# A change to a kernel

A Trainium2 kernel in raw Bass. Each change is traced through the code before it is run; then its result is given, and at the end why.

## The inputs

The reference program's inputs, by name, type and shape:

~~~text
L0_attn_X: float32 [8, 512, 128]
L0_attn_W_KQV: float32 [384, 128]
L0_attn_W_O: float32 [128, 128]
L0_ffn_norm_scale: float32 [128]
L0_ffn_gate_w: float32 [128, 8]
L0_ffn_gate_b: float32 [8]
L0_ffn_mlp1_w: float32 [8, 128, 512]
L0_ffn_mlp1_b: float32 [8, 512]
L0_ffn_mlp2_w: float32 [8, 256, 128]
L0_ffn_mlp2_b: float32 [8, 128]
~~~

## The kernel

This version passes the check below. Parts that the changes do not touch are left out, as marked.

~~~python
from contextlib import ExitStack
import numpy as np
import concourse.bass as bass
from concourse import mybir
F32 = mybir.dt.float32
BF16 = mybir.dt.bfloat16
I32 = mybir.dt.int32
U32 = mybir.dt.uint32
ALU = mybir.AluOpType
ACT = mybir.ActivationFunctionType
AX = mybir.AxisListType
P = 128
B, S, D = 8, 512, 128
H, DH = 16, 8
E, I = 8, 256
NQ = S // P
NT = B * NQ
HG = 4
NG = H // HG
HALF = H // 2
VC = 16
LIMIT, ALPHA, EPS, THETA = 7.0, 1.702, 1e-5, 10000.0
MASKED = -1e30
K_PART = (0, 0, 0, 1, 1, 2)
Q_PART = (0, 1, 2, 0, 1, 0)
MROW = 96
PT_AT = (0, 640, 1024, 512)
PT_COLS = 1280
UNITS = 5
STEPS = UNITS * H // 2
W1_AT, W2_AT, B2_AT, B1_AT = 0, 2 * I, 2 * I + 2 * D, 2 * I + 2 * D + D // 2
W_COLS = B1_AT + 8
GLU_B, LIN_LO, LIN_HI, LIN_B = (B1_AT + 2 * n for n in range(4))
NF = (B * S * 2) // P + E
XBUF, FBUF, WBUF = 3, 3, 3
MASKED_BY_PE = (0, 6, 7)
SELECTS = 3
def every_512(head):
    return bass.AP(tensor=head.tensor, offset=head.offset, ap=[head.ap[0], [512, 3], [1, P]])
def timeline():
    at = {i: [[] for _ in range(STEPS)] for i in range(-2, B + 2)}
    def put(i, k, name, which):
        at[i + k // STEPS][k % STEPS].append((name, which))
    for b in range(B):
        i = b - 2
# ... lines 46 to 58 left out
            put(b - 1, k + 2, "mout", (b, f))
            put(b - 1, k + 4, "min", (b, f))
        put(b, 5, "xv", b)
        put(b, 7, "V", b)
        for j in range(H // 2):
            if b not in MASKED_BY_PE:
                put(b, 5 * j + 5, "sel", (b, j))
        for g in range(NG):
            for kt in range(NQ):
                put(b, 10 * g + 12 + kt, "pv", (b, g, kt))
            put(b, 10 * g + 16, "oc", (b, g))
            put(b, 10 * g + 18, "OT", (b, g))
        put(b, 50, "AT", b)
        put(b, 52, "WO", b)
    put(-2, 5, "logits", 0)
    put(-2, 6, "rank", 0)
    put(-2, 6, "route", 0)
    put(-2, 8, "wload", 0)
    put(-2, 13, "rowt", 0)
    put(-2, 14, "e2", 0)
    put(-2, 15, "weigh", 0)
    put(-2, 20, "bias", 0)
    put(-1, 30, "bload", 0)
    for n in range(2 * NT):
        put(-1 if n < SCATTER_FIRST else 0, n if n < SCATTER_FIRST else (n - SCATTER_FIRST), "scatter", n)
    for n in range(NF + 2):
        i, k = 1 + n // SLOTS, (n % SLOTS) * STEPS // SLOTS
        if n < NF:
            put(i, k - 3, "xload", n)
            put(i, k - 1, "wcopy", n)
            put(i, k + 2, "H", n)
            put(i, k + 3, "tanh", n)
            put(i, k + 4, "glu", n)
        put(i, k, "F", n)
        if n >= 2:
            put(i, k + 1, "yout", n)
    for c in range(B):
        i, k = (6, 10 * c) if c < 4 else (7, 9 * (c - 4))
        for r in range(2 * NQ):
            put(i, k + r, "gather", (c, r))
        put(i, k + 8, "cload", c)
        for m, d in enumerate((9, 10, 11, 12, 14)):
            put(i, k + d, "mix", (c, m))
        put(i, k + 13, "mtanh", c)
        late = (8 - i) * STEPS + 13 if c == B - 1 else k + 8
        put(i, late, "sload", c)
        late = late + 1 if c == B - 1 else k + 15
        put(i, late, "mix", (c, 5))
        put(i, late + 1, "mix", (c, 6))
        put(i, late + 2, "out", c)
    return at
SLOTS = 15
SCATTER_FIRST = 28
TIMELINE = timeline()
RING = ("Q", "V", "F", "H", "OT", "mT", "AT", "WO")
MIX = 7
def ordinals():
    nth, count, ring = {}, {}, []
    for i, steps in TIMELINE.items():
        for step in steps:
            for name, which in step:
                count[name] = count.get(name, 0) + 1
                nth[name, which] = count[name]
                if name in RING:
                    ring.append((name, which))
    return nth, ring
NTH, RING_USERS = ordinals()
RING_AT = {user: n for n, user in enumerate(RING_USERS)}
def steps():
    for i, ks in TIMELINE.items():
        for k, events in enumerate(ks):
            yield i, k, events
def atleast(eng, sem, n):
    if n > 0:
        eng.wait_ge(sem, n)
def build(nc, x_h, wq_h, wv_h, wo_h, cos_h, sin_h, scale_h, gate_w_h, gate_b_h, w1_h, b1_h, w2_h, b2_h, out_h):
    ctx = ExitStack()
    with ctx:
        def sb(name, shape, dt=F32):
            return ctx.enter_context(nc.sbuf_tensor(name, shape, dt))
        def sem(name):
            return ctx.enter_context(nc.semaphore(name))
        weights = sb("weights", [P, E, W_COLS])
        chosen = sb("chosen", [P, WBUF, W_COLS])
        w1, b1 = weights[:, :, W1_AT:W1_AT + 2 * I], weights[:, :, B1_AT:B1_AT + 4]
        b2 = weights[:, :, B2_AT:B1_AT].bitcast(BF16)
# ... lines 145 to 158 left out
        slot = sb("slot", [P, FBUF, 2 * P])
        glu, lin, tanh_g = (sb(n, [P, 2, I]) for n in ("glu", "lin", "tanh_g"))
        hid = lin
        rowmax = sb("rowmax", [P, NQ, H])
        msplit = sb("msplit", [P, 2, NQ, 3, HALF], BF16)
# ... lines 164 to 179 left out
        bank = ctx.enter_context(nc.psum_tensor("bank", [P, 8, 512], F32))
        ST_BANK, S_BANK, PV_BANK, RING_BANK = (0, 1), (2, 3), 4, (5, 6, 7)
        LOGIT_BANK, RANK_BANK = S_BANK
        X_AT, Y_AT = slice(0, P), slice(P, 2 * P)
        NE = NT * E
        lg, oh1, oh2, sc1, sc2, posb = (t[:, n, :] for t in (glu, lin, tanh_g) for n in range(2))
        tot, inc, cmpj = (actsT[:, 0:NE], actsT[:, NE:2 * NE], acts[:, 0:NE])
        cbf = acts[:, NE:NE + NE // 2].bitcast(BF16)
        small = chosen[:, 0, :]
        desc, jot, onef, v1, v2, nte, cn, e2, p1, idf = (small[:, NT * n:NT * (n + 1)] for n in range(10))
        desc = desc[:, 0:E]
        tio = small[:, NT * 10:NT * 10 + NF]
        ecmp = chosen[:, 1, 0:NF * E]
        esum, start8 = o_sb[:, 0:NF], o_sb[:, P:P + E]
        xnT = probs[:, 0, :, :].rearrange("p a b -> p (a b)")
        zero = probs[:, 1, 0:2, :].rearrange("p a b -> p (a b)")[:, 0:NF * D // 4]
        def cbuf(n):
            return xall[:, NQ * n:NQ * (n + 1), :]
        y_in = [[cbuf(0), cbuf(1)], [cbuf(2), cbuf(3)]]
        x_c, xn_c, s_c, t_c = cbuf(4), cbuf(5), cbuf(6), cbuf(7)
        def dram(name, shape, dt=F32):
            return nc.dram_tensor(name, shape, dt).ap()
        xnT_d = dram("xnT_d", (P, B * S))
        xn_d = dram("xn_d", (B * S, D))
        s_d = dram("s_d", (B * S, D))
        sorted_d = dram("sorted_d", (NF * P, D))
        y_d = dram("y_d", (NF * P, D))
        parts_d = dram("parts_d", (2, 2, 3, DH, H * S), BF16)
        m_d = dram("m_d", (2, 3, HALF * S), BF16)
        b2_d = dram("b2_d", (3, E * D), BF16)
        small_in, big_in = sem("small_in"), sem("big_in")
        ident_made, consts_made, stacks_made = sem("ident_made"), sem("consts_made"), sem("stacks_made")
        zeroed, zero_rows, xn_out, xnT_out, bias_out, bias_in = (sem(n) for n in (
            "zeroed", "zero_rows", "xn_out", "xnT_out", "bias_out", "bias_in"))
        scattered, routed, rows_scaled, weights_made, weights_chosen = (sem(n) for n in (
            "scattered", "routed", "rows_scaled", "weights_made", "weights_chosen"))
        x_in = [sem(f"x_in{n}") for n in range(B)]
        r_dve, sq_done, xnT_copied, e2_done = sem("r_dve"), sem("sq_done"), sem("xnT_copied"), sem("e2_done")
        xnT_ready, logits_ready, ranks_ready = sem("xnT_ready"), sem("logits_ready"), sem("ranks_ready")
        rows_ready = sem("rows_ready")
        st_ready, exp_done, s_ready, max_done = (sem(n) for n in ("st_ready", "exp_done", "s_ready", "max_done"))
        selected, pv_done, o_copied, acts_done = (sem(n) for n in ("selected", "pv_done", "o_copied", "acts_done"))
        recip_done, pv_zeroed = sem("recip_done"), sem("pv_zeroed")
        split_done, m_written = sem("split_done"), [sem(f"m_written{n}") for n in range(2)]
        m_in = [sem(f"m_in{n}") for n in range(2)]
        stack_in = [[sem(f"stack{par}_in{half}") for half in range(2)] for par in range(2)]
        xq_in, xv_in = sem("xq_in"), sem("xv_in")
        roped, qk_sum, hi_done, rest_done, mid_done, low_done, parts_out = (sem(n) for n in (
            "roped", "qk_sum", "hi_done", "rest_done", "mid_done", "low_done", "parts_out"))
        ready = {n: sem(f"{n}_ready") for n in RING}
        mT_copied, v_copied, aT_copied, s_copied, s_out = (sem(n) for n in (
            "mT_copied", "v_copied", "aT_copied", "s_copied", "s_out"))
        xs_in = [sem(f"xs_in{n}") for n in range(XBUF)]
        y_out = [sem(f"y_out{n}") for n in range(FBUF)]
        slot_copied, halves_read, tanh_done, prod_done, hid_done = (sem(n) for n in (
            "slot_copied", "halves_read", "tanh_done", "prod_done", "hid_done"))
        c_in, s_in, mix_step, mix_tanh, out_done = (sem(n) for n in ("c_in", "s_in", "mix_step", "mix_tanh", "out_done"))
        gathered = [sem("gathered0"), sem("gathered1")]
        reader = {"Q": (roped, 1), "V": (v_copied, 1), "F": (slot_copied, 1), "H": (halves_read, 2),
                  "OT": (acts_done, 1), "mT": (mT_copied, 1), "AT": (aT_copied, 1), "WO": (s_copied, 1)}
        def ring_bank(user):
            return bank[:, RING_BANK[RING_AT[user] % 3], :]
        def st_units(b, k):
            return b * STEPS + k + 1
        block = ctx.enter_context(nc.Block())
        @block.sync
        def _(sp):
            x_rows = x_h.rearrange("(b t p) d -> b p t d", p=P, t=NQ)
            xn_rows = xn_d.rearrange("(b t p) d -> b p t d", p=P, t=NQ)
            s_rows = s_d.rearrange("(b t p) d -> b p t d", p=P, t=NQ)
            out_rows = out_h.rearrange("(b t p) d -> b p t d", p=P, t=NQ)
            for b in range(B):
                sp.dma_start(xall[:, NQ * b:NQ * (b + 1), :], x_rows[b]).then_inc(x_in[b], 16)
            for dst, src in ((wq[:, :], wq_h), (scale[:, :], scale_h), (gate[:, :], gate_w_h), (cos[:, :], cos_h),
                             (sin[:, :], sin_h),
                             (gate_b[:, :], gate_b_h.partition_broadcast(P).rearrange("p a e -> p (a e)")),
                             (wv[:, :], wv_h), (wo[:, :], wo_h), (b1, b1_h.rearrange("p (e n) -> p e n", e=E)), (b2_raw[:, :], b2_h)):
                sp.dma_start(dst, src).then_inc(small_in, 16)
            for b in range(B):
                sp.wait_ge(rows_ready, NQ * (b + 1))
                sp.dma_start(xn_rows[b], xall[:, NQ * b:NQ * (b + 1), :]).then_inc(xn_out, 16)
            for b in range(B):
                sp.wait_ge(xnT_copied, b + 1)
                sp.dma_start(xnT_d[:, b * S:(b + 1) * S], xnT[:, b * S:(b + 1) * S]).then_inc(xnT_out, 16)
            sp.wait_ge(zeroed, 1)
            z_d = sorted_d.rearrange("(p q r) d -> q p (r d)", p=P, q=4)
            for q in range(4):
                sp.dma_start(z_d[q], zero).then_inc(zero_rows, 16)
            for i, k, events in steps():
                for name, a in events:
# ... lines 270 to 277 left out
                    elif name == "mout":
                        b, f = a
                        sp.wait_ge(mT_copied, NTH["mT", a])
                        atleast(sp, m_in[f], 16 * b)
                        sp.dma_start(m_d[f].rearrange("c (h q) -> (c h) q", h=HALF), mT[:, f, :]).then_inc(m_written[f], 16)
                    elif name == "min":
# ... lines 284 to 288 left out
                    elif name == "parts":
                        sp.wait_ge(low_done, NTH["low", a])
                        for half in range(2):
                            atleast(sp, stack_in[a % 2][half], STACK_LOADS * 16 * (a // 2))
                        sp.dma_start(parts_d[a % 2].rearrange("a c d (h q) -> (d h) (a c) q", h=H),
                                     parts[:, :, :, :].rearrange("p a c q -> p (a c) q")).then_inc(parts_out, 16)
# ... lines 295 to 318 left out
                    elif name == "xload":
                        if a == 0:
                            sp.wait_ge(scattered, 16 * 2 * NT)
                        atleast(sp, ready["F"], a - XBUF + 1)
                        sp.dma_start(xs[:, a % XBUF, :], sorted_d[a * P:(a + 1) * P, :]).then_inc(xs_in[a % XBUF], 16)
                    elif name == "yout":
                        sp.wait_ge(slot_copied, a + 1)
                        sp.dma_start(y_d[(a - 2) * P:(a - 1) * P, :], slot[:, a % FBUF, Y_AT]).then_inc(y_out[a % FBUF], 16)
                    elif name == "WO":
                        sp.wait_ge(s_copied, a + 1)
                        sp.dma_start(s_rows[a], s_sb[:, :].rearrange("p (t d) -> p t d", t=NQ)).then_inc(s_out, 16)
                    elif name == "cload":
                        atleast(sp, mix_step, MIX * a)
                        sp.dma_start(x_c, x_rows[a]).then_inc(c_in, 16)
                        sp.dma_start(xn_c, xn_rows[a]).then_inc(c_in, 16)
                    elif name == "sload":
                        atleast(sp, mix_step, MIX * a)
                        sp.wait_ge(s_out, 16 * (a + 1))
                        sp.dma_start(s_c, s_rows[a]).then_inc(s_in, 16)
# ... lines 338 to 342 left out
            for s in range(FBUF):
                sp.wait_ge(y_out[s], 16 * NF // FBUF)
        @block.gpsimd
        def _(pool):
            n_made = [0]
            def made(ins):
                n_made[0] += 1
                ins.then_inc(consts_made, 1)
                return n_made[0]
            nc.gpsimd.memset(ident[:, :], 0.0).then_inc(ident_made, 1)
            pool.wait_ge(ident_made, 1)
            nc.gpsimd.affine_select(out=ident[:, :], in_=ident[:, :], compare_op=ALU.not_equal, fill=1.0,
                                    base=0, pattern=[[-1, P]], channel_multiplier=1).then_inc(ident_made, 1)
            nc.gpsimd.memset(zero, 0.0).then_inc(zeroed, 1)
            made(nc.gpsimd.memset(mask2[:, :, :], 0.0))
            made(nc.gpsimd.memset(ltri[:, :], 1.0))
            made(nc.gpsimd.memset(onesb[:, :], 1.0))
            b = made(nc.gpsimd.memset(ones3[:, :], 0.0))
            pool.wait_ge(consts_made, b)
            b = made(nc.gpsimd.memset(ones3[0:3, :], 1.0))
            pool.wait_ge(consts_made, b)
            made(nc.gpsimd.affine_select(out=mask2[:, :, :], in_=mask2[:, :, :], compare_op=ALU.is_ge, fill=MASKED,
                                         base=0, pattern=[[0, 2], [-1, P]], channel_multiplier=1))
            made(nc.gpsimd.affine_select(out=ltri[:, :], in_=ltri[:, :], compare_op=ALU.is_gt, fill=0.0,
                                         base=0, pattern=[[1, P]], channel_multiplier=-1))
            pool.wait_ge(ident_made, 2)
            made(nc.gpsimd.tensor_copy(identb[:, :], ident[:, :]))
            made(nc.gpsimd.iota(desc, pattern=[[-1, E]], base=E, channel_multiplier=0, allow_small_or_imprecise_dtypes=True))
            made(nc.gpsimd.iota(jot, pattern=[[P, NT]], base=0, channel_multiplier=0, allow_small_or_imprecise_dtypes=True))
            made(nc.gpsimd.iota(tio, pattern=[[1, NF]], base=0, channel_multiplier=0, allow_small_or_imprecise_dtypes=True))
            made(nc.gpsimd.memset(onef, 1.0))
            assert n_made[0] == CONSTS
            for n, t in enumerate(ks + qs):
                nc.gpsimd.memset(t[:, :, :].bitcast(F32), 0.0).then_inc(stacks_made, 1)
            nc.gpsimd.memset(vs[:, :, :, :], 0.0).then_inc(stacks_made, 1)
            nc.gpsimd.memset(weights[:, :, B2_AT:B1_AT], 0.0).then_inc(stacks_made, 1)
            pool.wait_ge(stacks_made, 6)
            for t in ks:
                nc.gpsimd.memset(t[MROW:P, :, :], 1.0).then_inc(stacks_made, 1)
            pool.wait_ge(stacks_made, 8)
            nc.gpsimd.memset(vs[:, :, :, DH:DH + 1], 1.0).then_inc(stacks_made, 1)
            assert STACK_SETS == 9
            for i, k, events in steps():
                for name, a in events:
                    if name == "sel":
                        b, j = a
                        pool.wait_ge(exp_done, st_units(b, UNITS * (j + 1) - 1))
                        h0 = 2 * j % HG
                        heads = probs[:, j // 2 % 2, h0:h0 + 2, :]
                        for blk in (every_512(heads[:, 0, :]), every_512(heads[:, 1, :]), heads[:, :, PT_AT[1]:PT_AT[1] + P]):
                            nc.gpsimd.affine_select(out=blk, in_=blk, compare_op=ALU.is_ge, fill=0.0, base=0,
                                                    pattern=[[0, blk.shape[1]], [1, P]],
                                                    channel_multiplier=-1).then_inc(selected, 1)
                    elif name == "sum":
                        pool.wait_ge(roped, NTH["Q", (a, 3)])
                        nc.gpsimd.tensor_tensor(qk[:, :, :], qk[:, :, :], qk_sin[:, :, :], ALU.add).then_inc(qk_sum, 1)
                    elif name == "rest":
                        pool.wait_ge(hi_done, NTH["hi", a])
                        nc.gpsimd.tensor_tensor(qk[:, :, :], qk[:, :, :], parts[:, :, 0, :], ALU.subtract).then_inc(rest_done, 1)
                    elif name == "low":
                        pool.wait_ge(mid_done, NTH["mid", a])
                        nc.gpsimd.tensor_tensor(parts[:, :, 2, :], qk[:, :, :], parts[:, :, 1, :], ALU.subtract).then_inc(low_done, 1)
                    elif name == "scatter":
                        if a == 0:
                            pool.wait_ge(routed, 1)
                            pool.wait_ge(rows_scaled, NT)
                            pool.wait_ge(zero_rows, 64)
                        s, t = a % 2, a // 2
                        nc.gpsimd.indirect_dma_start(
                            out=sorted_d, out_offset=bass.IndirectOffsetOnAxis(ap=index[:, s, t:t + 1], axis=0),
                            in_=xall[:, t, :], in_offset=None).then_inc(scattered, 16)
                    elif name == "gather":
                        c, r = a
                        if c == 0 and r == 0:
                            pool.wait_ge(scattered, 16 * 2 * NT)
                            for s in range(FBUF):
                                pool.wait_ge(y_out[s], 16 * NF // FBUF)
                        if r == 0 and c >= 2:
                            pool.wait_ge(mix_step, MIX * (c - 1))
                        s, t = r // NQ, r % NQ
                        nc.gpsimd.indirect_dma_start(
                            out=y_in[c % 2][s][:, t, :], out_offset=None, in_=y_d,
                            in_offset=bass.IndirectOffsetOnAxis(ap=index[:, s, NQ * c + t:NQ * c + t + 1], axis=0)
                            ).then_inc(gathered[c % 2], 16)
        @block.scalar
        def _(act):
            act.wait_ge(r_dve, R_VAR)
            nc.scalar.activation(sq[:, :], va[:, :], ACT.Sqrt).then_inc(sq_done, 1)
            for b in range(B):
                act.wait_ge(xnT_ready, b + 1)
                nc.scalar.copy(xnT[:, b * S:(b + 1) * S], bank[:, b % 4, :]).then_inc(xnT_copied, 1)
                if b == 3:
                    act.wait_ge(r_dve, R_MS)
                    nc.scalar.activation(sq[:, :], va[:, :], ACT.Sqrt).then_inc(sq_done, 1)
            def exponentials(b, k):
# ... lines 438 to 454 left out
            for i, k, events in steps():
                if 0 <= i < B:
                    exponentials(i, k)
                for name, a in events:
                    if name == "oc":
                        b, g = a
                        act.wait_ge(pv_done, NTH["pv", (b, g, NQ - 1)])
                        atleast(act, ready["OT"], NTH["oc", a] - 1)
                        nc.scalar.copy(o_sb[:, :], bank[:, PV_BANK, :]).then_inc(o_copied, 1)
                    elif name == "V":
# ... lines 465 to 471 left out
                    elif name == "mT":
                        b, f = a
                        act.wait_ge(ready["mT"], NTH["mT", a])
                        atleast(act, m_written[f], 16 * b)
                        nc.scalar.copy(mT[:, f, :], ring_bank((name, a))[0:3 * HALF, 0:256].bitcast(BF16)).then_inc(mT_copied, 1)
                    elif name == "hi":
                        act.wait_ge(qk_sum, NTH["sum", a])
                        atleast(act, parts_out, 16 * a)
                        nc.scalar.copy(parts[:, :, 0, :], qk[:, :, :]).then_inc(hi_done, 1)
                    elif name == "mid":
                        act.wait_ge(rest_done, NTH["rest", a])
                        nc.scalar.copy(parts[:, :, 1, :], qk[:, :, :]).then_inc(mid_done, 1)
                    elif name == "e2":
                        act.wait_ge(r_dve, R_TOP)
                        nc.scalar.activation(e2, e2, ACT.Exp).then_inc(e2_done, 1)
                    elif name == "AT":
                        act.wait_ge(ready["AT"], NTH["AT", a])
                        atleast(act, ready["WO"], a)
                        nc.scalar.copy(actsT[:, :], ring_bank((name, a))).then_inc(aT_copied, 1)
                    elif name == "WO":
                        act.wait_ge(ready["WO"], NTH["WO", a])
                        nc.scalar.copy(s_sb[:, :], ring_bank((name, a))).then_inc(s_copied, 1)
                    elif name == "wcopy":
                        if a == 0:
                            act.wait_ge(routed, 1)
                            act.wait_ge(weights_made, 1)
                            act.wait_ge(bias_in, 16)
                        atleast(act, ready["F"], a)
                        e = act.value_load(expert[0:1, a:a + 1], min_val=0, max_val=E - 1)
                        src = weights[:, :, :].rearrange("p e n -> p (e n)")[:, bass.ds(e * W_COLS, W_COLS)]
                        nc.scalar.copy(chosen[:, a % WBUF, :], src).then_inc(weights_chosen, 1)
                    elif name == "F":
                        act.wait_ge(ready["F"], a + 1)
                        if a - FBUF >= 2:
                            act.wait_ge(y_out[a % FBUF], 16 * youts(a - FBUF))
                        cols = slot_columns(a)
                        nc.scalar.copy(slot[:, a % FBUF, cols], ring_bank((name, a))[:, cols]).then_inc(slot_copied, 1)
                    elif name == "tanh":
                        act.wait_ge(halves_read, 2 * a + 1)
                        atleast(act, prod_done, a - 1)
                        nc.scalar.activation(tanh_g[:, a % 2, :], glu[:, a % 2, :], ACT.Tanh, scale=ALPHA / 2).then_inc(tanh_done, 1)
                    elif name == "mtanh":
                        act.wait_ge(mix_step, MIX * a + 4)
                        nc.scalar.activation(y_in[a % 2][1], y_in[a % 2][0], ACT.Tanh, scale=0.5).then_inc(mix_tanh, 1)
        @block.vector
        def _(dve):
            n_r = [0]
            def link(ins):
                n_r[0] += 1
                ins.then_inc(r_dve, 1)
                dve.wait_ge(r_dve, n_r[0])
            v = nc.vector
            for t in range(NT):
                if t % NQ == 0:
                    dve.wait_ge(x_in[t // NQ], 16)
                ins = v.bn_stats(stats[:, t, :], xall[:, t, :])
            link(ins)
            for t in range(NT):
                ins = v.bn_aggr(mv[:, t, :], stats[:, t, :])
            link(ins)
            link(v.tensor_scalar(va[:, :], mv[:, :, 1], EPS, None, ALU.add))
            assert n_r[0] == R_VAR
            def rsqrt(dst, n_act):
                dve.wait_ge(sq_done, n_act)
                link(v.reciprocal(dst, sq[:, :]))
                link(v.tensor_tensor(rt[:, :], dst, dst, ALU.mult))
                link(v.tensor_tensor(rt[:, :], rt[:, :], va[:, :], ALU.mult))
                link(v.tensor_scalar(rt[:, :], rt[:, :], -0.5, 1.5, ALU.mult, ALU.add))
                link(v.tensor_tensor(dst, dst, rt[:, :], ALU.mult))
            rsqrt(rs[:, :], 1)
            link(v.tensor_tensor(rt[:, :], rs[:, :], rs[:, :], ALU.mult))
            link(v.tensor_tensor(rt[:, :], rt[:, :], mv[:, :, 1], ALU.mult))
            link(v.tensor_scalar(va[:, :], rt[:, :], EPS, None, ALU.add))
            assert n_r[0] == R_MS
            for t in range(NT):
# ... lines 547 to 549 left out
            dve.wait_ge(small_in, 16 * SMALL_LOADS)
            link(v.tensor_scalar(gate[:, :], gate[:, :], scale[:, 0:1], None, ALU.mult))
            assert n_r[0] == R_GATE
            rsqrt(rr[:, :], 2)
            def te(ap):
                return ap.rearrange("p (t e) -> p t e", e=E)
            def et(ap):
                return ap.rearrange("p (e t) -> p e t", e=E)
            def over_e(ap):
                return ap.unsqueeze(2).to_broadcast([P, NT, E])
            def over_t(ap):
                return ap.unsqueeze(1).to_broadcast([P, NT, E])
            def top(vm, oh):
                link(v.tensor_reduce(vm, te(lg), AX.X, ALU.max))
                link(v.tensor_tensor(te(sc1), te(lg), over_e(vm), ALU.is_ge))
                link(v.tensor_tensor(te(sc1), te(sc1), over_t(desc), ALU.mult))
                link(v.tensor_reduce(idf, te(sc1), AX.X, ALU.max))
                link(v.tensor_tensor(te(oh), over_t(desc), over_e(idf), ALU.is_equal))
            def route():
                dve.wait_ge(logits_ready, 1)
                dve.wait_ge(consts_made, CONSTS)
                link(v.tensor_tensor(te(lg), te(bank[:, LOGIT_BANK, 0:NE]), over_e(rr[:, :]), ALU.mult))
                link(v.tensor_tensor(te(lg), te(lg), over_t(gate_b[:, :]), ALU.add))
                top(v1, oh1)
                link(v.scalar_tensor_tensor(te(lg), te(oh1), MASKED, te(lg), ALU.mult, ALU.add))
                top(v2, oh2)
                link(v.tensor_tensor(cbf, oh1, oh2, ALU.add))
                assert n_r[0] == R_CNT
                link(v.tensor_tensor(e2, v2, v1, ALU.subtract))
# ... lines 579 to 581 left out
                for e in range(E):
                    ins = v.tensor_tensor_scan(et(inc)[:, e, :], onef, et(tot)[:, e, :], 0.0, ALU.mult, ALU.add)
                link(ins)
                link(v.tensor_tensor(et(cmpj), et(inc)[:, :, NT - 1:NT].to_broadcast([P, E, NT]),
                                     jot.unsqueeze(1).to_broadcast([P, E, NT]), ALU.is_gt))
                link(v.tensor_reduce(nte[:, 0:E], et(cmpj), AX.X, ALU.add))
                link(v.tensor_tensor_scan(cn[:, 0:E], onef[:, 0:E], nte[:, 0:E], 0.0, ALU.mult, ALU.add))
                link(v.tensor_tensor(start8, cn[:, 0:E], nte[:, 0:E], ALU.subtract))
                link(v.tensor_tensor(et(inc), et(inc), et(tot), ALU.subtract))
                link(v.tensor_tensor(te(posb), te(bank[:, RANK_BANK, 0:NE]), et(inc).rearrange("p e t -> p t e"), ALU.add))
                assert n_r[0] == R_RANKS
                link(v.scalar_tensor_tensor(te(posb), over_t(start8), float(P), te(posb), ALU.mult, ALU.add))
                for s, oh in enumerate((oh1, oh2)):
                    link(v.tensor_tensor(sc2, oh, posb, ALU.mult))
                    link(v.tensor_reduce(idf, te(sc2), AX.X, ALU.add))
                    link(v.tensor_copy(index[:, s, :], idf))
                e_cmp = ecmp[0:1, :].rearrange("p (t e) -> p t e", e=E)
                link(v.tensor_tensor(e_cmp, tio[0:1, :].unsqueeze(2).to_broadcast([1, NF, E]),
                                     cn[0:1, 0:E].unsqueeze(1).to_broadcast([1, NF, E]), ALU.is_ge))
                link(v.tensor_reduce(esum[0:1, :], e_cmp, AX.X, ALU.add))
                v.tensor_scalar(expert[:, :], esum[0:1, :], float(E - 1), None, ALU.min).then_inc(routed, 1)
            def row_maxima(b, k):
                u, j = k % UNITS, k // UNITS
# ... lines 605 to 615 left out
            for i, k, events in steps():
                if -1 <= i < B - 1:
                    row_maxima(i + 1, k)
                for name, a in events:
                    if name == "msplit":
# ... lines 621 to 626 left out
                        nm = msplit[:, f, :, :, :]
                        v.tensor_scalar(nm[:, :, 0, :], mx, -1.0, None, ALU.mult).then_inc(split_done, 1)
                        dve.wait_ge(split_done, done + 1)
                        v.scalar_tensor_tensor(mrest[:, :, :], mx, -1.0, nm[:, :, 0, :], ALU.mult, ALU.subtract).then_inc(split_done, 1)
# ... lines 631 to 636 left out
                    elif name == "rowt":
                        dve.wait_ge(xn_out, 16 * B)
                        dve.wait_ge(xnT_ready, B)
                        for t in range(NT):
                            v.tensor_scalar(xall[:, t, :], xall[:, t, :], rr[:, t:t + 1], None, ALU.mult).then_inc(rows_scaled, 1)
                    elif name == "weigh":
                        dve.wait_ge(e2_done, 1)
                        link(v.tensor_scalar(p1, e2, 1.0, None, ALU.add))
                        link(v.reciprocal(p1, p1))
                        link(v.tensor_scalar(wts[:, 0, :], p1, 0.5, None, ALU.mult))
                        link(v.tensor_tensor(wts[:, 1, :], wts[:, 0, :], e2, ALU.mult))
                    elif name == "bias":
                        dve.wait_ge(big_in, 32)
                        v.tensor_scalar(w1, w1, scale[:, 0:1], None, ALU.mult)
                        lin_b = b1[:, :, 2:4]
                        v.tensor_scalar(weights[:, :, LIN_HI:LIN_HI + 2], lin_b, -1.0, LIMIT, ALU.mult, ALU.add)
                        link(v.tensor_scalar(weights[:, :, LIN_B:LIN_B + 2], lin_b, 1.0, None, ALU.add))
                        link(v.tensor_scalar(weights[:, :, LIN_LO:LIN_LO + 2], lin_b, -1.0, -LIMIT, ALU.mult, ALU.add))
                        link(v.tensor_scalar(b2_raw[:, :], b2_raw[:, :], 2.0, None, ALU.mult))
                        link(v.tensor_copy(b2_parts[:, 0, :], b2_raw[:, :]))
                        link(v.tensor_tensor(b2_raw[:, :], b2_raw[:, :], b2_parts[:, 0, :], ALU.subtract))
                        link(v.tensor_copy(b2_parts[:, 1, :], b2_raw[:, :]))
                        v.tensor_tensor(b2_parts[:, 2, :], b2_raw[:, :], b2_parts[:, 1, :], ALU.subtract).then_inc(weights_made, 1)
                    elif name == "Q":
                        b, c = a
                        dve.wait_ge(ready["Q"], NTH["Q", a])
                        if c == 0:
                            atleast(dve, low_done, b)
                        dst, tab = ((qk, cos), (qk_sin, sin))[c % 2]
                        v.tensor_tensor(dst[:, c // 2, :], ring_bank((name, a)), tab[:, :], ALU.mult).then_inc(roped, 1)
                    elif name == "H":
                        src = ring_bank((name, a))
                        w = chosen[:, a % WBUF, :]
                        dve.wait_ge(ready["H"], a + 1)
                        for c in range(2):
                            ins = v.tensor_scalar(glu[:, a % 2, P * c:P * (c + 1)], src[:, P * c:P * (c + 1)],
                                                  w[:, GLU_B + c:GLU_B + c + 1], LIMIT, ALU.add, ALU.min)
                        ins.then_inc(halves_read, 1)
                        for c in range(2):
                            ins = v.tensor_scalar(lin[:, a % 2, P * c:P * (c + 1)], src[:, I + P * c:I + P * (c + 1)],
                                                  w[:, LIN_LO + c:LIN_LO + c + 1], w[:, LIN_HI + c:LIN_HI + c + 1],
                                                  ALU.max, ALU.min)
                        ins.then_inc(halves_read, 1)
                    elif name == "glu":
                        dve.wait_ge(tanh_done, a + 1)
                        v.scalar_tensor_tensor(glu[:, a % 2, :], tanh_g[:, a % 2, :], 1.0, glu[:, a % 2, :],
                                               ALU.add, ALU.mult).then_inc(prod_done, 1)
                        dve.wait_ge(prod_done, a + 1)
                        for c in range(2):
                            at = slice(P * c, P * (c + 1))
                            ins = v.scalar_tensor_tensor(hid[:, a % 2, at], lin[:, a % 2, at],
                                                         chosen[:, a % WBUF, LIN_B + c:LIN_B + c + 1], glu[:, a % 2, at],
                                                         ALU.add, ALU.mult)
                        ins.then_inc(hid_done, 1)
                    elif name == "OT":
                        b, g = a
                        dve.wait_ge(ready["OT"], NTH["OT", a])
                        o4 = ring_bank((name, a)).rearrange("p (t c r) -> p t c r", t=NQ, c=HG)
                        v.reciprocal(recip[:, :, :], o4[:, :, :, DH]).then_inc(recip_done, 1)
                        dve.wait_ge(recip_done, NTH["OT", a])
                        atleast(dve, s_out, 16 * b)
                        dst = acts[:, :].rearrange("p (t g c d) -> p t g c d", t=NQ, g=NG, c=HG)[:, :, g, :, :]
                        v.tensor_tensor(dst, o4[:, :, :, 0:DH], recip[:, :, :].unsqueeze(3).to_broadcast([P, NQ, HG, DH]),
                                        ALU.mult).then_inc(acts_done, 1)
                    elif name == "mix":
                        c, m = a
                        y1, y2 = y_in[c % 2]
                        if m in (0, 1):
                            wt = wts[:, m, NQ * c:NQ * (c + 1)].unsqueeze(2).to_broadcast([P, NQ, D])
                            dve.wait_ge(gathered[c % 2], 16 * 2 * NQ * (c // 2 + 1))
                            ins = v.tensor_tensor((y1, y2)[m], (y1, y2)[m], wt, ALU.mult)
                        else:
                            dve.wait_ge(mix_step, MIX * c + m)
                        if m == 2:
                            ins = v.tensor_tensor(y1, y1, y2, ALU.add)
                        elif m == 3:
                            dve.wait_ge(c_in, 32 * (c + 1))
                            ins = v.tensor_tensor(y1, y1, xn_c, ALU.add)
                        elif m == 4:
                            dve.wait_ge(mix_tanh, c + 1)
                            ins = v.scalar_tensor_tensor(y1, y2, 1.0, y1, ALU.add, ALU.mult)
                        elif m == 5:
                            dve.wait_ge(s_in, 16 * (c + 1))
                            ins = v.tensor_tensor(y1, y1, s_c, ALU.mult)
                        elif m == 6:
                            atleast(dve, out_done, 16 * c)
                            ins = v.scalar_tensor_tensor(t_c, y1, 0.5, x_c, ALU.mult, ALU.add)
                        ins.then_inc(mix_step, 1)
        @block.tensor
        def _(pe):
# ... lines 727 to 734 left out
            def score_keys_by_queries(b, k):
                u, j, par = k % UNITS, k // UNITS, b % 2
                ha, hb = 2 * j, 2 * j + 1
                if k in (0, STEPS // 2):
                    pe.wait_ge(m_in[k // (STEPS // 2)], 16 * (b + 1))
                atleast(pe, exp_done, st_units(b, k) - 2)
                out = bank[:, ST_BANK[k % 2], :]
                todo = {0: ((ha, 0, 0),), 1: ((ha, 3, 0), (ha, 1, 128)), 2: ((hb, 0, 0),), 3: ((hb, 3, 0), (hb, 1, 128)),
# ... lines 743 to 757 left out
            def score_queries_by_keys(b, k):
# ... lines 759 to 762 left out
                if b == 0 and k == 0:
                    pe.wait_ge(r_dve, R_RANKS)
                atleast(pe, max_done, st_units(b, k) - 2)
                out = bank[:, S_BANK[k % 2], :]
                todo = {0: ((ha, 3, 0),), 1: ((ha, 2, 0), (ha, 0, 384)), 2: ((hb, 3, 0),), 3: ((hb, 2, 0), (hb, 0, 384)),
# ... lines 768 to 779 left out
            for i, k, events in steps():
# ... lines 781 to 784 left out
                for name, a in events:
# ... lines 786 to 796 left out
                    elif name == "pv":
                        b, g, kt = a
                        if kt == 0:
                            if b in MASKED_BY_PE:
                                pe.wait_ge(exp_done, st_units(b, 2 * UNITS * (g + 1) - 1))
                            else:
                                pe.wait_ge(selected, SELECTS * NTH["sel", (b, 2 * g + 1)])
                            atleast(pe, o_copied, NTH["oc", (b, g)] - 1)
                            if g == 0:
                                pe.wait_ge(v_copied, b + 1)
# ... lines 807 to 853 left out
                    elif name == "F":
                        if a == 0:
                            pe.wait_ge(weights_chosen, 1)
                        if a >= 2:
                            pe.wait_ge(hid_done, a - 1)
                            w = chosen[:, (a - 2) % WBUF, :]
                            for c in range(2):
                                nc.tensor.matmul(dst[:, Y_AT], hid[:, a % 2, P * c:P * (c + 1)],
                                                 w[:, W2_AT + D * c:W2_AT + D * (c + 1)], start=(c == 0), stop=False)
                            ins = nc.tensor.matmul(dst[:, Y_AT], ones3[:, :], w[:, B2_AT:B1_AT].bitcast(BF16), start=False, stop=True)
# ... lines 864 to 866 left out
                    elif name == "H":
                        pe.wait_ge(slot_copied, a + 1)
                        pe.wait_ge(weights_chosen, a + 1)
                        w = chosen[:, a % WBUF, :]
                        for c in range(2 * I // P):
                            ins = nc.tensor.matmul(dst[:, P * c:P * (c + 1)], w[:, P * c:P * (c + 1)], slot[:, a % FBUF, X_AT],
                                                   start=True, stop=True)
                    ins.then_inc(ready[name], 1)
SMALL_LOADS, STACK_LOADS = 10, 9
CONSTS, STACK_SETS = 12, 9
R_VAR, R_MS, R_GATE, R_CNT, R_TOP, R_RANKS = 3, 11, 12, 31, 32, 40
def slot_columns(n):
    return slice(0 if n < NF else P, P if n < 2 else 2 * P)
def youts(n):
    return len(range(n, 1, -FBUF))
def rope_tables():
    inv = (1.0 / np.float32(THETA) ** (np.arange(0, DH, 2, dtype=np.float32) / np.float32(DH))).astype(np.float32)
    f = np.arange(S, dtype=np.float32)[None, :] * inv[:, None]
    cos, sin = np.cos(f.astype(np.float64)), np.sin(f.astype(np.float64))
    cos = np.repeat(cos, 2, axis=0)
    sin = np.stack([-sin, sin], axis=1).reshape(DH, S)
    return tuple(np.ascontiguousarray(np.repeat(t, H, axis=0).astype(np.float32)) for t in (cos, sin))
def kernel(L0_attn_X, L0_attn_W_KQV, L0_attn_W_O, L0_ffn_norm_scale, L0_ffn_gate_w, L0_ffn_gate_b,
# ... lines 890 to 910 left out
    aps = [nc.dram_tensor("in_" + n, a.shape, mybir.dt.from_np(a.dtype), kind="ExternalInput").ap() for n, a in arrays.items()]
    out = nc.dram_tensor("out", (B * S, D), F32, kind="ExternalOutput").ap()
# ... lines 913 to 916 left out
~~~

## The check

Each version is built for the chip and then run in the instruction-level simulator with its race detector on. The run must end, and the outputs must be finite and agree with the reference within bounds. A version can fail by a data race, a semaphore race, a deadlock, NaN or inf, wrong values, a read of memory that it has not written, or a refusal by the build. The simulator fills memory that was never written with NaN and refuses most reads of bytes that still belong to an earlier tile.

## Change 1, to the kernel above

~~~diff
--- before.py
+++ after.py
@@ -88,6 +88,7 @@
             put(i, k - 1, "wcopy", n)
             put(i, k + 2, "H", n)
             put(i, k + 3, "tanh", n)
+            put(i, k + 3, "lift", n)
             put(i, k + 4, "glu", n)
         put(i, k, "F", n)
         if n >= 2:
@@ -402,6 +403,14 @@
                     elif name == "low":
                         pool.wait_ge(mid_done, NTH["mid", a])
                         nc.gpsimd.tensor_tensor(parts[:, :, 2, :], qk[:, :, :], parts[:, :, 1, :], ALU.subtract).then_inc(low_done, 1)
+                    elif name == "lift":
+                        pool.wait_ge(halves_read, 2 * (a + 1))
+                        for c in range(2):
+                            at = slice(P * c, P * (c + 1))
+                            ins = nc.gpsimd.scalar_tensor_tensor(lin[:, a % 2, at], lin[:, a % 2, at],
+                                                                 chosen[:, a % WBUF, LIN_B + c:LIN_B + c + 1], glu[:, a % 2, at],
+                                                                 ALU.add, ALU.mult)
+                        ins.then_inc(prod_done, 1)
                     elif name == "scatter":
                         if a == 0:
                             pool.wait_ge(routed, 1)
@@ -508,7 +517,7 @@
                         nc.scalar.copy(slot[:, a % FBUF, cols], ring_bank((name, a))[:, cols]).then_inc(slot_copied, 1)
                     elif name == "tanh":
                         act.wait_ge(halves_read, 2 * a + 1)
-                        atleast(act, prod_done, a - 1)
+                        atleast(act, hid_done, a - 1)
                         nc.scalar.activation(tanh_g[:, a % 2, :], glu[:, a % 2, :], ACT.Tanh, scale=ALPHA / 2).then_inc(tanh_done, 1)
                     elif name == "mtanh":
                         act.wait_ge(mix_step, MIX * a + 4)
@@ -679,15 +688,9 @@
                         ins.then_inc(halves_read, 1)
                     elif name == "glu":
                         dve.wait_ge(tanh_done, a + 1)
-                        v.scalar_tensor_tensor(glu[:, a % 2, :], tanh_g[:, a % 2, :], 1.0, glu[:, a % 2, :],
-                                               ALU.add, ALU.mult).then_inc(prod_done, 1)
                         dve.wait_ge(prod_done, a + 1)
-                        for c in range(2):
-                            at = slice(P * c, P * (c + 1))
-                            ins = v.scalar_tensor_tensor(hid[:, a % 2, at], lin[:, a % 2, at],
-                                                         chosen[:, a % WBUF, LIN_B + c:LIN_B + c + 1], glu[:, a % 2, at],
-                                                         ALU.add, ALU.mult)
-                        ins.then_inc(hid_done, 1)
+                        v.scalar_tensor_tensor(hid[:, a % 2, :], tanh_g[:, a % 2, :], 1.0, lin[:, a % 2, :],
+                                               ALU.add, ALU.mult).then_inc(hid_done, 1)
                     elif name == "OT":
                         b, g = a
                         dve.wait_ge(ready["OT"], NTH["OT", a])
~~~

### Trace

1. The diff, hunk by hunk.
- Timeline: a new event "lift" at step k + 3 for each n < NF, between "tanh" and "glu".
- gpsimd: "lift" waits on halves_read, reads lin, chosen (the LIN_B columns) and glu, writes lin in place in two column halves, and increments prod_done once.
- scalar: the tanh reuse guard moves from prod_done to hid_done, with count a - 1.
- vector: the first product is removed together with its prod_done increment. The wait on prod_done stays. One full-width instruction writes hid, which is lin, and increments hid_done.

2. Arithmetic. The old result was ((tanh + 1) * glu) as one factor and (lin + LIN_B) as the other. The new code computes lin' = (lin + LIN_B) * glu, then hid = (tanh + 1) * lin'. These are the same three factors in another association, in F32. The new order needs glu unmodified, and nothing writes glu after H now. Only fp32 rounding differs.

3. Who makes the bytes before lift reads them? H(a) on the vector queue writes both glu halves, then both lin halves, giving halves_read = 2a + 1 and 2a + 2. Lift waits `halves_read, 2 * (a + 1)`: for a = 0 that is 2, for a = 35 it is 72, for a = 71 it is 144. The wait covers glu and lin. The Trainium skill's GPSIMD page says that a wait on a producer's semaphore is what orders Pool against other work, and this wait does that. The increment sits on the last of each pair; the vector queue is strict FIFO, so the earlier half precedes it. The LIN_B columns come from wcopy(a): weights_chosen a + 1, then PE H(a), then ready["H"], then vector H(a), then halves_read. That chain is transitive and closed.

4. Does one increment on the second Pool instruction cover the first? The c = 0 and c = 1 halves touch columns 0 to 127 and 128 to 255, so they do not depend on each other. Each Q7 core runs its share in order, and the second instruction completes only when all eight cores have finished it. A completed second instruction therefore implies a completed first. No Pool instruction reads what the previous one wrote on other cores, because partitions match lane for lane. The stale-partition warning does not apply.

5. The vector read of lin'. "glu" waits tanh_done ≥ a + 1 and prod_done ≥ a + 1. Only lift increments prod_done in the printed lines, once per a, so the counts are a = 0: 1, a = 35: 36, a = 71: 72. Writing hid over lin in place is elementwise with identical access patterns. PE F(a + 2) waits hid_done ≥ a + 1, which this instruction supplies.

6. Reuse of tanh_g[a % 2]. The previous reader is now the vector instruction of a - 2, which increments hid_done to a - 1. The tanh guard `atleast(act, hid_done, a - 1)` gives 1 for a = 2 and 70 for a = 71. Exactly the reader is covered. The old prod_done guard would have named lift, which does not read tanh_g, so the moved wait fits.

7. Reuse of glu[a % 2] by H(a + 2). Its readers are tanh(a) on ACT and lift(a) on Pool. The vector queue runs glu(a) at k + 4 with waits on both. Slot offsets are n * 40 // 15 = 0, 2, 5, 8, 10, 13, so H(a + 2) is at k(a + 2) + 2, at least k(a) + 7. Both waits lie ahead of it on the same queue.

8. Reuse of lin[a % 2] by H(a + 2). Readers are lift(a), the vector instruction, and PE F(a + 2). PE H(a + 2) waits slot_copied a + 3, which needs ready["F"] ≥ a + 3, so F(a + 2) has read hid. Vector H(a + 2) waits ready["H"] for that matmul. The order is complete.

9. Does wcopy(a + 3) overwrite chosen[a % 3] while Pool reads it? It waits `atleast(act, ready["F"], a)` with its own index, so a + 3: F(0) to F(a + 2) are done. F(a + 2) needed hid_done a + 1, which needed prod_done a + 1. Lift(a) has ended.

10. Can the Pool queue block? All 64 scatters lie at i = -1 (28) and i = 0 (36, k 0 to 35), before lift(0) at i = 1, k = 3; xload(0), which waits for all scatters, is not starved. Lift(71) is at i = 5, k = 29 + 3 = 32, before gather (0, 0) at i = 6, k = 0, which waits for all y_out. In between, lift at step t waits only for vector H at t - 1. The sel for a pv group is at 10g + 10 at the latest and the pv at 10g + 12, so PE work up to t - 1 depends on sels Pool has already passed. A sel at 5j + 5 waits exponentials through unit 5j + 4. Vector glu at t + 1 waits lift at t, and tanh(a) waits glu(a - 2), at least a step earlier. The placements of sum, rest and low are left out; their printed waits go to Q, hi and mid. No printed wait points forward in the timeline.

11. Do other queues react to the new name? "lift" is not in RING, so ring banks and RING_AT do not shift; NTH gains only extra keys. PE's filter lines are left out; other non-ring names such as "tanh" already pass them.

12. Engine legality. All lift operands are F32 SBUF: lin, glu and chosen. No PSUM is touched. The [P, 1] scalar has the same dtype. Whether scalar_tensor_tensor is accepted on this engine is not stated by the Trainium skill, which shows tensor_tensor only as an example of elementwise work. The engine runs elementwise loops in software, and no printed rule forbids the form. Vector instructions keep both SBUF inputs at partition 0.

13. Weighing. The data paths, counts and queue orders close. The riskiest new access is Pool's read of glu and in-place write of lin, closed by `pool.wait_ge(halves_read, 2 * (a + 1))` in front and `dve.wait_ge(prod_done, a + 1)` behind. The remaining doubt is a build refusal of the instruction on gpsimd. The forecast is a pass.

Verdict before the run: it passes the check (chance of passing: 71 in 100).

### Result

The version was refused by the build.

~~~text
ValueError: I-1048: Engine Pool is invalid for TensorScalarPtr instruction. Must be DVE. A scalar_tensor_tensor runs only on the Vector engine (DVE), and the compiler refuses the program. Use nc.vector.scalar_tensor_tensor
  line 916, in kernel: build(nc, *aps, out)
  line 346, in build: @block.gpsimd
  line 410, in _: ins = nc.gpsimd.scalar_tensor_tensor(lin[:, a % 2, at], lin[:, a % 2, at],
~~~

## Trying a fix

The message says that the Pool engine is invalid for a TensorScalarPtr instruction and that scalar_tensor_tensor runs only on DVE. Line 410 is the call that the new "lift" event makes on nc.gpsimd, so the build stops before anything runs. Step 12 left the form's legality open; steps 12 and 13 treated it as a doubt and forecast a pass. No other printed gpsimd line uses the form. The repair can compute (lin + LIN_B) * glu on Pool with an instruction that this queue already uses, tensor_tensor. The bias pair LIN_B, LIN_B + 1 is broadcast over 128 columns each. Two instructions then depend through lin, so the add needs its own increment and a Pool wait. With two prod_done increments per lift, the vector wait becomes 2 * (a + 1).

~~~diff
--- before.py
+++ after.py
@@ -406,10 +406,9 @@
                     elif name == "lift":
                         pool.wait_ge(halves_read, 2 * (a + 1))
-                        for c in range(2):
-                            at = slice(P * c, P * (c + 1))
-                            ins = nc.gpsimd.scalar_tensor_tensor(lin[:, a % 2, at], lin[:, a % 2, at],
-                                                                 chosen[:, a % WBUF, LIN_B + c:LIN_B + c + 1], glu[:, a % 2, at],
-                                                                 ALU.add, ALU.mult)
-                        ins.then_inc(prod_done, 1)
+                        halves = lin[:, a % 2, :].rearrange("p (c q) -> p c q", c=2)
+                        lin_b = chosen[:, a % WBUF, LIN_B:LIN_B + 2].unsqueeze(2).to_broadcast([P, 2, P])
+                        nc.gpsimd.tensor_tensor(halves, halves, lin_b, ALU.add).then_inc(prod_done, 1)
+                        pool.wait_ge(prod_done, 2 * a + 1)
+                        nc.gpsimd.tensor_tensor(lin[:, a % 2, :], lin[:, a % 2, :], glu[:, a % 2, :], ALU.mult).then_inc(prod_done, 1)
                     elif name == "scatter":
                         if a == 0:
@@ -689,5 +688,5 @@
                     elif name == "glu":
                         dve.wait_ge(tanh_done, a + 1)
-                        dve.wait_ge(prod_done, a + 1)
+                        dve.wait_ge(prod_done, 2 * (a + 1))
                         v.scalar_tensor_tensor(hid[:, a % 2, :], tanh_g[:, a % 2, :], 1.0, lin[:, a % 2, :],
                                                ALU.add, ALU.mult).then_inc(hid_done, 1)
~~~

Pool now runs only tensor_tensor, as "sum", "rest" and "low" do. The add brings prod_done to 2a + 1 and the product to 2a + 2; for a = 71 that is 143 and 144, and the vector engine waits for 144. The broadcast has the shape used in "mix". New risks are ALU.mult or a zero-step operand on Pool, and a left-out line that touches these buffers. The tanh guard on hid_done and the WBUF reuse chain still hold, so a pass is likely. Chance of passing: 88 in 100.

The patched version passed the check.

The pass confirms that the build accepts `tensor_tensor` with `ALU.mult` and a broadcast LIN_B operand on Pool, and that `prod_done` waits of 2a + 1 and 2 * (a + 1) hold; it was not run on a chip. The patch cures the fault for the check. It gives up the two fused instructions, one for each column half, for two full-width ones of which the second depends on the first. The broadcast is built as in "mix", but its shape is [P, 2, P] and not [P, NQ, D]. The LIN_B add could also stand in the vector "H" event, untried. "Pool now runs only tensor_tensor" holds for "lift" alone: the queue still issues `affine_select` and indirect DMAs.

## Why change 1 failed

The deciding rule comes from the message: a fused scalar_tensor_tensor is accepted on the Vector engine and refused on Pool. It is a rule of the build about instruction and engine, so semaphores, counts and shapes play no part. In the kernel before the change the same fused form stood under `v.scalar_tensor_tensor`, with `v = nc.vector`, and that choice of engine protected it.

On a chip. The build refuses this version, so no program exists and nothing reaches a chip.

The trace in hindsight. Step 12 went wrong. It wrote "no printed rule forbids the form" and leaned on that absence and on the engine's software loops. Neither shows that the build accepts this form on Pool. Step 13 kept "a build refusal of the instruction on gpsimd" as its remaining doubt but still forecast a pass.

The printed code gave a warning, though not proof. Every `scalar_tensor_tensor` in the printed lines before the change is issued on the vector engine. The printed gpsimd block shows memset, affine_select, tensor_copy, iota, tensor_tensor and indirect DMA. The change's lift added the first fused scalar-and-tensor instruction to that printed block.

The deciding ordering steps 3, 6 and 10 hold on a recount: the `halves_read` waits are 2, 72 and 144, the tanh guard at a = 71 is 70, and lift(71) is at i = 5, k = 32. The patched version keeps those waits and placements and passed. They concern ordering, which the build's refusal never reached.

To carry over. When a change moves an instruction to another engine, check that exact instruction form against the engine, not only its dtypes and memory. By the message `scalar_tensor_tensor` runs only on the Vector engine; the compiler refused it on Pool, while it took `tensor_tensor` with a broadcast operand in the patched version.
